# A change to a kernel

A Trainium2 kernel in raw Bass. Each change is traced through the code before it is run; then its result is given, and at the end why.

## The reference

~~~python
import numpy as np
import jax
import jax.numpy as jnp
def _softmax(x, axis=-1):
    return jax.nn.softmax(x, axis=axis)
def _gelu(x):
    return jax.nn.gelu(x, approximate=True)
def _silu(x):
    return jax.nn.silu(x)
def _sigmoid(x):
    return jax.nn.sigmoid(x)
def _layernorm(x, axis=-1, eps=1e-05):
    m = jnp.mean(x, axis=axis, keepdims=True)
    v = jnp.var(x, axis=axis, keepdims=True)
    return (x - m) / jnp.sqrt(v + eps)
def _scatter_add(tgt, idx, src, axis=0):
    return tgt.at[idx].add(src)
def _segment_sum(src, seg, n):
    return jax.ops.segment_sum(src, seg, n)
kernel_name = 'mk_adj_resnorm_d1_adj_r2_a5696c'
def setup_inputs(seed: int=0):
    np.random.seed(seed)
    _w = jnp.asarray
    def _rec_inputs():
        import jax
        import jax.numpy as jnp
        _gk = jax.random.key(seed)
        x = -0.0005207 + 1.001 * jax.random.normal(jax.random.fold_in(_gk, 1), (4096, 128), jnp.float32)
        _a = jax.random.bernoulli(jax.random.fold_in(_gk, 2), 0.000488281, (4096, 4096))
        _a = jnp.logical_or(_a, jnp.swapaxes(_a, -1, -2))
        _a = jnp.logical_or(_a, jnp.eye(4096, dtype=bool))
        _af = _a.astype(jnp.float32)
        _af = _af * jax.random.uniform(jax.random.fold_in(_gk, 3), (4096, 4096), jnp.float32, 0.05, 5.41998)
        adj = _af
        return (x, adj)
    x, adj = _rec_inputs()
    def _L0_gnn_setup():
        import jax, jax.numpy as jnp
        import numpy as np
        N = 4096
        C = 128
        key = jax.random.key(seed)
        k1, k2, k3 = jax.random.split(key, 3)
        x = jax.random.normal(k1, (N, C), dtype=jnp.float32)
        evals = jax.random.uniform(k2, (N,), dtype=jnp.float32)
        evecs = jax.random.normal(k3, (N, N), dtype=jnp.float32)
        t = jnp.ones((1,), dtype=jnp.float32)
        return {'x': x, 'evals': evals, 'evecs': evecs, 't': t}
    _L0_gnn_all = _L0_gnn_setup()
    _L0_gnn_in = {k: v for k, v in _L0_gnn_all.items() if k in ('evals', 't')}
    del _L0_gnn_all
    return {'x': x, 'adj': adj, 'L0_gnn_evals': _L0_gnn_in['evals'], 'L0_gnn_t': _L0_gnn_in['t']}
def reference(x, adj, L0_gnn_evals, L0_gnn_t):
    import jax
    import jax.numpy as jnp
    def _L0_gnn_ref(x, evals, evecs, t):
        import jax, jax.numpy as jnp
        import numpy as np
        N = 4096
        C = 128
        t_eff = jnp.clip(t[0], 1e-08, None)
        x_spec = jnp.einsum('nk,nc->kc', evecs, x)
        coefs = jnp.exp(-evals * t_eff)[:, None]
        out = jnp.einsum('nk,kc->nc', evecs, coefs * x_spec)
        return out
    x = _layernorm(x + _L0_gnn_ref(x, L0_gnn_evals, adj, L0_gnn_t), axis=-1)
    return x
_drawn_inputs = setup_inputs
def setup_inputs(seed=0):
    import zlib
    import numpy as np
    out = dict(_drawn_inputs(seed))
    spreads = {}
    factors = {}
    for name, (base, spread) in spreads.items():
        noise = np.random.default_rng([zlib.crc32(name.encode()), seed]).standard_normal(out[name].shape)
        drawn = base * np.exp(spread * noise) if base else spread * noise
        out[name] = jnp.asarray(drawn.astype(out[name].dtype))
    for name, factor in factors.items():
        out[name] = (out[name] * factor).astype(out[name].dtype)
    return out
~~~

## The kernel

This version passes the check below.

~~~python
from contextlib import ExitStack
import concourse.bass as bass
from concourse import mybir
F32 = mybir.dt.float32
F32R = mybir.dt.float32r
ALU = mybir.AluOpType
ACT = mybir.ActivationFunctionType
P = 128
W = 512
U = W // P
SLOTS = 16
EPS = 1e-5
T_MIN = 1e-8
def heat_layernorm(nc: bass.Bass, x: bass.AP, adj: bass.AP, evals: bass.AP, t: bass.AP, out: bass.AP):
    N, C = x.shape
    G = N // W
    B = N // W
    GROUPS = B * G
    LAG = G + 1
    KT = N // P
    TURNS = (GROUPS - LAG) // SLOTS
    LOOPED = TURNS * SLOTS
    assert C == P and N % W == 0 and SLOTS == 2 * G and B % 2 == 0
    x_rows = x.rearrange("(g p u) c -> g p u c", p=P, u=U)
    out_rows = out.rearrange("(g p u) c -> g p u c", p=P, u=U)
    adj_rows = adj.rearrange("(g p u) k -> g p u k", p=P, u=U)
    with ExitStack() as ctx:
        def sb(name, shape, dt=F32):
            return ctx.enter_context(nc.sbuf_tensor(name, shape, dt))
        def sem(name):
            return ctx.enter_context(nc.semaphore(name))
        adj_sb = sb("adj_sb", [P, SLOTS, U, W])
        x_hi = sb("x_hi", [P, G, U, C], F32R)
        x_lo = sb("x_lo", [P, G, U, C], F32R)
        acc = sb("acc", [P, G, W])
        a_hi = sb("a_hi", [P, 2, W], F32R)
        a_lo = sb("a_lo", [P, 2, W], F32R)
        at_hi = sb("at_hi", [P, 2, W], F32R)
        at_lo = sb("at_lo", [P, 2, W], F32R)
        y_sb = sb("y_sb", [P, W])
        s_hi = sb("s_hi", [P, 2, U, C], F32R)
        s_lo = sb("s_lo", [P, 2, U, C], F32R)
        ident = sb("ident", [P, P])
        evals_sb = sb("evals_sb", [KT, P])
        t_sb = sb("t_sb", [KT, 1])
        neg_t = sb("neg_t", [KT, 1])
        coef_rows = sb("coef_rows", [KT, P])
        coef = sb("coef", [P, KT])
        eps_sb = sb("eps_sb", [P, 1])
        stats = sb("stats", [P, U, 6])
        mean_var = sb("mean_var", [P, 2, U, 2])
        std = sb("std", [P, 2, U])
        rstd = sb("rstd", [P, 2, U])
        shift = sb("shift", [P, 2, U])
        y_ps = ctx.enter_context(nc.psum_tensor("y_ps", [P, 2, W], F32))
        o_ps = ctx.enter_context(nc.psum_tensor("o_ps", [P, 2, W], F32))
        at_ps = ctx.enter_context(nc.psum_tensor("at_ps", [P, U, W], F32))
        x_loaded = [sem(f"x_loaded{g}") for g in range(G)]
        adj_loaded = [sem(f"adj_loaded{k}") for k in range(SLOTS)]
        spectrum_loaded = sem("spectrum_loaded")
        out_stored = sem("out_stored")
        ident_zeroed = sem("ident_zeroed")
        ident_ready = sem("ident_ready")
        t_clipped = sem("t_clipped")
        t_ready = sem("t_ready")
        eps_ready = sem("eps_ready")
        coef_rows_ready = sem("coef_rows_ready")
        coef_transposed = sem("coef_transposed")
        coef_ready = sem("coef_ready")
        x_hi_ready = sem("x_hi_ready")
        x_lo_ready = sem("x_lo_ready")
        x_transposed = sem("x_transposed")
        a_hi_ready = sem("a_hi_ready")
        a_lo_ready_dve = sem("a_lo_ready_dve")
        a_lo_ready_pool = sem("a_lo_ready_pool")
        first_done = sem("first_done")
        at_transposed = sem("at_transposed")
        at_hi_ready = sem("at_hi_ready")
        at_lo_ready = sem("at_lo_ready")
        second_done = sem("second_done")
        acc_written = sem("acc_written")
        y_copied = sem("y_copied")
        y_transposed = sem("y_transposed")
        s_scaled = sem("s_scaled")
        s_hi_ready = sem("s_hi_ready")
        s_ready = sem("s_ready")
        rows_transposed = sem("rows_transposed")
        stats_ready = sem("stats_ready")
        mean_var_ready = sem("mean_var_ready")
        std_ready = sem("std_ready")
        rstd_ready = sem("rstd_ready")
        shift_ready = sem("shift_ready")
        rows_ready = sem("rows_ready")
        PROLOGUE = LAG * U
        def finished(i):
            return i - LAG - 1 - (GROUPS - G)
        def starts_block(i):
            return i % G == 0 and G <= i <= GROUPS
        block = ctx.enter_context(nc.Block())
        @block.sync
        def _(sp):
            def load(slot, g, b):
                return sp.dma_start(adj_sb[:, slot], adj_rows[g, :, :, bass.ts(b, W)]).then_inc(adj_loaded[slot], 16)
            for i in range(SLOTS):
                if i < G:
                    sp.dma_start(acc[:, i].rearrange("p (u c) -> p u c", u=U), x_rows[i]).then_inc(x_loaded[i], 16)
                load(i, i % G, i // G)
            with sp.Fori(0, GROUPS // SLOTS - 1) as turn:
                for v in range(SLOTS):
                    sp.wait_ge(at_transposed, turn * (SLOTS * U) + (v + 1) * U)
                    load(v, v % G, turn * 2 + (2 + v // G))
            for g in range(G):
                sp.wait_ge(rows_ready, U * (g + 1))
                sp.dma_start(out_rows[g], adj_sb[:, g, 0].rearrange("p (u c) -> p u c", u=U)).then_inc(out_stored, 16)
            sp.wait_ge(out_stored, 16 * G)
        @block.gpsimd
        def _(pool):
            pool.memset(ident[:], 0.0).then_inc(ident_zeroed, 1)
            pool.wait_ge(ident_zeroed, 1)
            pool.affine_select(out=ident[:], in_=ident[:], compare_op=ALU.not_equal, fill=1.0, base=0,
                               pattern=[[-1, P]], channel_multiplier=1).then_inc(ident_ready, 1)
            def split_low(n, at):
                pool.wait_ge(a_hi_ready, at + 1)
                pool.tensor_tensor(a_lo[:, n % 2], adj_sb[:, n // U % SLOTS, n % U], a_hi[:, n % 2].bitcast(F32),
                                   ALU.subtract).then_inc(a_lo_ready_pool, 1)
            with pool.Fori(0, TURNS) as turn:
                for n in range(PROLOGUE, PROLOGUE + SLOTS * U):
                    split_low(n, turn * (SLOTS * U) + n)
            for n in range(PROLOGUE + LOOPED * U, GROUPS * U):
                split_low(n, n)
        @block.scalar
        def _(act):
            act.dma_start(evals_sb[:], evals.rearrange("(k p) -> k p", p=P)).then_inc(spectrum_loaded, 16)
            act.dma_start(t_sb[:], t.rearrange("(a b) -> a b", a=1).to_broadcast([KT, 1])).then_inc(spectrum_loaded, 16)
            act.wait_ge(spectrum_loaded, 32)
            act.wait_ge(t_ready, 1)
            act.activation(coef_rows[:], evals_sb[:], ACT.Exp, scale=neg_t[:]).then_inc(coef_rows_ready, 1)
            def split_high(n, turn=0):
                i = n // U
                if n % U == 0:
                    act.wait_ge(adj_loaded[i % SLOTS], turn * 16 + 16 * (i // SLOTS + 1))
                if n >= 2:
                    act.wait_ge(first_done, turn * (SLOTS * U) + (n - 1))
                act.activation(a_hi[:, n % 2], adj_sb[:, i % SLOTS, n % U], ACT.Copy).then_inc(a_hi_ready, 1)
            def split_high_transposed(m, turn=0):
                act.wait_ge(at_transposed, turn * (SLOTS * U) + (m + 1))
                if m >= 2:
                    act.wait_ge(second_done, turn * (SLOTS * U) + (m - 1))
                act.activation(at_hi[:, m % 2], at_ps[:, m % U], ACT.Copy).then_inc(at_hi_ready, 1)
            def copy_y(b, turn=0):
                act.wait_ge(first_done, turn * (SLOTS * U) + G * U * (b + 1))
                if b >= 1:
                    act.wait_ge(s_ready, turn * 2 + b)
                act.activation(y_sb[:], y_ps[:, b % 2], ACT.Copy).then_inc(y_copied, 1)
            def split_s_high(b, turn=0):
                act.wait_ge(s_scaled, turn * 2 + (b + 1))
                if b >= 2:
                    act.wait_ge(second_done, turn * (SLOTS * U) + G * U * (b - 1))
                act.activation(s_hi[:, b % 2], y_sb[:].rearrange("p (u c) -> p u c", u=U), ACT.Copy).then_inc(s_hi_ready, 1)
            def step(i, turn=0):
                j = i - LAG
                for u in range(U):
                    if i < GROUPS:
                        split_high(i * U + u, turn)
                    if starts_block(i) and u == 1:
                        copy_y(i // G - 1, turn)
                    if j >= 0:
                        split_high_transposed(j * U + u, turn)
                    if starts_block(i) and u == 3:
                        split_s_high(i // G - 1, turn)
                    if u == 1 and finished(i) >= 1:
                        normalise(finished(i) - 1)
                    if u == 3 and finished(i) >= 0:
                        deviation(finished(i))
            def deviation(g):
                act.wait_ge(mean_var_ready, g + 1)
                if g >= 2:
                    act.wait_ge(rstd_ready, g - 1)
                act.activation(std[:, g % 2], mean_var[:, g % 2, :, 1], ACT.Sqrt, bias=eps_sb[:]).then_inc(std_ready, 1)
            def normalise(g):
                act.wait_ge(shift_ready, g + 1)
                for u in range(U):
                    act.activation(adj_sb[:, g, 0, u * C:(u + 1) * C], y_ps[:, g % 2, u * C:(u + 1) * C], ACT.Identity,
                                   scale=rstd[:, g % 2, u:u + 1], bias=shift[:, g % 2, u:u + 1]).then_inc(rows_ready, 1)
            for g in range(G):
                act.wait_ge(x_loaded[g], 16)
                act.activation(x_hi[:, g], acc[:, g].rearrange("p (u c) -> p u c", u=U), ACT.Copy).then_inc(x_hi_ready, 1)
                step(g)
            step(G)
            with act.Fori(0, TURNS) as turn:
                for i in range(LAG, LAG + SLOTS):
                    step(i, turn)
            act.wait_ge(eps_ready, 1)
            for i in range(LAG + LOOPED, GROUPS + LAG):
                step(i)
            normalise(G - 2)
            deviation(G - 1)
            normalise(G - 1)
        @block.vector
        def _(dve):
            dve.memset(eps_sb[:], EPS).then_inc(eps_ready, 1)
            dve.wait_ge(spectrum_loaded, 32)
            dve.tensor_scalar(neg_t[:], t_sb[:], T_MIN, -1.0, ALU.max, ALU.mult).then_inc(t_ready, 1)
            def split_low_transposed(m, turn=0):
                dve.wait_ge(at_hi_ready, turn * (SLOTS * U) + (m + 1))
                dve.tensor_tensor(at_lo[:, m % 2], at_ps[:, m % U], at_hi[:, m % 2].bitcast(F32),
                                  ALU.subtract).then_inc(at_lo_ready, 1)
            def accumulate(j, turn=0):
                dve.wait_ge(second_done, turn * (SLOTS * U) + U * (j + 1))
                dve.tensor_tensor(acc[:, j % G], o_ps[:, j % 2], acc[:, j % G], ALU.add).then_inc(acc_written, 1)
            def scale_s(b, turn=0):
                dve.wait_ge(y_transposed, turn * 2 + (b + 1))
                c = coef[:, bass.ds(turn * (2 * U) + b * U, U)].unsqueeze(2).to_broadcast([P, U, C])
                dve.tensor_tensor(y_sb[:].rearrange("p (u c) -> p u c", u=U),
                                  y_ps[:, b % 2].rearrange("p (u c) -> p u c", u=U), c, ALU.mult).then_inc(s_scaled, 1)
            def split_s_low(b, turn=0):
                dve.wait_ge(s_hi_ready, turn * 2 + (b + 1))
                dve.tensor_tensor(s_lo[:, b % 2], y_sb[:].rearrange("p (u c) -> p u c", u=U),
                                  s_hi[:, b % 2].bitcast(F32), ALU.subtract).then_inc(s_ready, 1)
            def step(i, turn=0):
                j = i - LAG
                for u in range(U):
                    m = j * U + u
                    if j >= 0 and m + 1 < GROUPS * U:
                        split_low_transposed(m + 1, turn)
                    if starts_block(i) and u == 2:
                        scale_s(i // G - 1, turn)
                    if starts_block(i) and u == 3:
                        split_s_low(i // G - 1, turn)
                    if u == 2 and finished(i) >= 0:
                        statistics(finished(i))
                    if u == 3 and finished(i) >= 0:
                        shift_and_scale(finished(i))
                if j >= 0:
                    accumulate(j, turn)
            def statistics(g):
                dve.wait_ge(rows_transposed, g + 1)
                for u in range(U):
                    dve.bn_stats(stats[:, u], y_ps[:, g % 2, u * C:(u + 1) * C]).then_inc(stats_ready, 1)
                dve.wait_ge(stats_ready, U * (g + 1))
                if g >= 2:
                    dve.wait_ge(std_ready, g - 1)
                for u in range(U):
                    last = dve.bn_aggr(mean_var[:, g % 2, u], stats[:, u])
                last.then_inc(mean_var_ready, 1)
            def shift_and_scale(g):
                dve.wait_ge(std_ready, g + 1)
                if g >= 2:
                    dve.wait_ge(rows_ready, U * (g - 1))
                dve.reciprocal(rstd[:, g % 2], std[:, g % 2]).then_inc(rstd_ready, 1)
                dve.wait_ge(rstd_ready, g + 1)
                dve.scalar_tensor_tensor(shift[:, g % 2], mean_var[:, g % 2, :, 0], -1.0, rstd[:, g % 2],
                                         ALU.mult, ALU.mult).then_inc(shift_ready, 1)
            for g in range(G):
                dve.wait_ge(x_hi_ready, g + 1)
                dve.tensor_tensor(x_lo[:, g], acc[:, g].rearrange("p (u c) -> p u c", u=U),
                                  x_hi[:, g].bitcast(F32), ALU.subtract).then_inc(x_lo_ready, 1)
                for n in range(g * U, (g + 1) * U):
                    dve.wait_ge(a_hi_ready, n + 1)
                    dve.tensor_tensor(a_lo[:, n % 2], adj_sb[:, g, n % U], a_hi[:, n % 2].bitcast(F32),
                                      ALU.subtract).then_inc(a_lo_ready_dve, 1)
                dve.wait_ge(x_transposed, g + 1)
                dve.wait_ge(x_lo_ready, g + 1)
                dve.tensor_copy(acc[:, g], at_ps[:, g % U]).then_inc(acc_written, 1)
                if g == 0:
                    dve.wait_ge(coef_transposed, 1)
                    dve.tensor_copy(coef[:], o_ps[:, 0, 0:KT]).then_inc(coef_ready, 1)
            for n in range(G * U, PROLOGUE):
                dve.wait_ge(a_hi_ready, n + 1)
                dve.tensor_tensor(a_lo[:, n % 2], adj_sb[:, n // U, n % U], a_hi[:, n % 2].bitcast(F32),
                                  ALU.subtract).then_inc(a_lo_ready_dve, 1)
            dve.wait_ge(coef_ready, 1)
            step(G)
            split_low_transposed(0)
            with dve.Fori(0, TURNS) as turn:
                for i in range(LAG, LAG + SLOTS):
                    step(i, turn)
            for i in range(LAG + LOOPED, GROUPS + LAG):
                step(i)
            statistics(G - 1)
            shift_and_scale(G - 1)
        @block.tensor
        def _(pe):
            pe.wait_ge(ident_ready, 1)
            def transpose_tiles(m):
                for u in range(U):
                    last = pe.transpose(at_ps[:, m % U, u * P:(u + 1) * P],
                                        adj_sb[:, m // U % SLOTS, u, m % U * P:(m % U + 1) * P], ident[:])
                last.then_inc(at_transposed, 1)
            def first_product(n, turn=0):
                i, y = n // U, y_ps[:, n // U // G % 2]
                g, u = i % G, n % U
                first, end = g == 0 and u == 0, g == G - 1 and u == U - 1
                pe.wait_ge(a_hi_ready, turn * (SLOTS * U) + (n + 1))
                if first and i // G >= 2:
                    pe.wait_ge(s_scaled, turn * 2 + (i // G - 1))
                pe.matmul(y, x_hi[:, g, u], a_hi[:, n % 2], start=first, stop=False)
                pe.matmul(y, x_lo[:, g, u], a_hi[:, n % 2], start=False, stop=False)
                if n < PROLOGUE:
                    pe.wait_ge(a_lo_ready_dve, n + 1)
                else:
                    pe.wait_ge(a_lo_ready_pool, turn * (SLOTS * U) + (n + 1 - PROLOGUE))
                pe.matmul(y, x_hi[:, g, u], a_lo[:, n % 2], start=False, stop=end).then_inc(first_done, 1)
            def second_product(m, turn=0):
                j, k, o = m // U, m % U, o_ps[:, m // U % 2]
                s = j // G % 2
                if k == 0:
                    if j % G == 0:
                        pe.wait_ge(s_ready, turn * 2 + (j // G + 1))
                    pe.wait_ge(acc_written, turn * SLOTS + (G + j - 1))
                pe.wait_ge(at_hi_ready, turn * (SLOTS * U) + (m + 1))
                pe.matmul(o, s_hi[:, s, k], at_hi[:, m % 2], start=k == 0, stop=False)
                pe.matmul(o, s_lo[:, s, k], at_hi[:, m % 2], start=False, stop=False)
                pe.wait_ge(at_lo_ready, turn * (SLOTS * U) + (m + 1))
                pe.matmul(o, s_hi[:, s, k], at_lo[:, m % 2], start=False, stop=k == U - 1).then_inc(second_done, 1)
            def transpose_y(b, turn=0):
                pe.wait_ge(y_copied, turn * 2 + (b + 1))
                for u in range(U):
                    last = pe.transpose(y_ps[:, b % 2, u * C:(u + 1) * C], y_sb[:, u * P:(u + 1) * P], ident[:])
                last.then_inc(y_transposed, 1)
            def step(i, turn=0):
                j = i - LAG
                for u in range(U):
                    m = j * U + u
                    if j >= 0 and m + 1 < GROUPS * U:
                        transpose_tiles(m + 1)
                    if i < GROUPS:
                        first_product(i * U + u, turn)
                    if starts_block(i) and u == 1:
                        transpose_y(i // G - 1, turn)
                    if j >= 0:
                        second_product(m, turn)
                    if u == 1 and finished(i) >= 0:
                        transpose_rows(finished(i))
            def transpose_rows(g):
                pe.wait_ge(acc_written, G + GROUPS - G + g + 1)
                if g >= 2:
                    pe.wait_ge(rows_ready, U * (g - 1))
                for u in range(U):
                    last = pe.transpose(y_ps[:, g % 2, u * C:(u + 1) * C], acc[:, g, u * P:(u + 1) * P], ident[:])
                last.then_inc(rows_transposed, 1)
            for g in range(G):
                pe.wait_ge(x_loaded[g], 16)
                if g >= U:
                    pe.wait_ge(acc_written, g - U + 1)
                for u in range(U):
                    last = pe.transpose(at_ps[:, g % U, u * P:(u + 1) * P], acc[:, g, u * C:(u + 1) * C], ident[:])
                last.then_inc(x_transposed, 1)
                if g == 0:
                    pe.wait_ge(coef_rows_ready, 1)
                    pe.transpose(o_ps[:, 0, 0:KT], coef_rows[:], ident[0:KT, 0:KT]).then_inc(coef_transposed, 1)
                pe.wait_ge(x_lo_ready, g + 1)
                step(g)
            step(G)
            pe.wait_ge(acc_written, U + 1)
            transpose_tiles(0)
            with pe.Fori(0, TURNS) as turn:
                for i in range(LAG, LAG + SLOTS):
                    step(i, turn)
            for i in range(LAG + LOOPED, GROUPS + LAG):
                step(i)
            transpose_rows(G - 1)
def kernel(x, adj, L0_gnn_evals, L0_gnn_t):
    import numpy as np
    from concourse import bacc
    from concourse.bass_utils import run_bass_kernel_spmd
    nc = bacc.Bacc("TRN2", target_bir_lowering=False, num_devices=1)
    given = {"x": x, "adj": adj, "evals": L0_gnn_evals, "t": L0_gnn_t}
    arrays = {name: np.ascontiguousarray(a) for name, a in given.items()}
    ins = [nc.dram_tensor(name, a.shape, mybir.dt.from_np(a.dtype), kind="ExternalInput").ap()
           for name, a in arrays.items()]
    out = nc.dram_tensor("out", arrays["x"].shape, F32, kind="ExternalOutput").ap()
    heat_layernorm(nc, *ins, out)
    return run_bass_kernel_spmd(nc, [arrays], core_ids=[0]).results[0]["out"]
~~~

## The check

Each version is built for the chip and then run in the instruction-level simulator with its race detector on. The run must end, and the outputs must be finite and agree with the reference within bounds. A version can fail by a data race, a semaphore race, a deadlock, NaN or inf, wrong values, a read of memory that it has not written, or a refusal by the build. The simulator fills memory that was never written with NaN and refuses most reads of bytes that still belong to an earlier tile.

## Change 1, to the kernel above

~~~diff
--- before.py
+++ after.py
@@ -33,10 +33,8 @@
         x_hi = sb("x_hi", [P, G, U, C], F32R)
         x_lo = sb("x_lo", [P, G, U, C], F32R)
         acc = sb("acc", [P, G, W])
-        a_hi = sb("a_hi", [P, 2, W], F32R)
-        a_lo = sb("a_lo", [P, 2, W], F32R)
-        at_hi = sb("at_hi", [P, 2, W], F32R)
-        at_lo = sb("at_lo", [P, 2, W], F32R)
+        hi = sb("hi", [P, 4, W], F32R)
+        lo = sb("lo", [P, 4, W], F32R)
         y_sb = sb("y_sb", [P, W])
         s_hi = sb("s_hi", [P, 2, U, C], F32R)
         s_lo = sb("s_lo", [P, 2, U, C], F32R)
@@ -92,6 +90,15 @@
         shift_ready = sem("shift_ready")
         rows_ready = sem("rows_ready")
         PROLOGUE = LAG * U
+        TAIL = (GROUPS - LAG) * U
+        def first_buffer(n):
+            return n % 4 if n < PROLOGUE else n % 2
+        def second_buffer(m):
+            return m % 4 if m >= TAIL else 2 + m % 2
+        def ahead(m):
+            return 2 if m >= TAIL else 1
+        def transposes_ahead(m):
+            return 3 if m >= TAIL else 1
         def finished(i):
             return i - LAG - 1 - (GROUPS - G)
         def starts_block(i):
@@ -121,7 +128,7 @@
                                pattern=[[-1, P]], channel_multiplier=1).then_inc(ident_ready, 1)
             def split_low(n, at):
                 pool.wait_ge(a_hi_ready, at + 1)
-                pool.tensor_tensor(a_lo[:, n % 2], adj_sb[:, n // U % SLOTS, n % U], a_hi[:, n % 2].bitcast(F32),
+                pool.tensor_tensor(lo[:, first_buffer(n)], adj_sb[:, n // U % SLOTS, n % U], hi[:, first_buffer(n)].bitcast(F32),
                                    ALU.subtract).then_inc(a_lo_ready_pool, 1)
             with pool.Fori(0, TURNS) as turn:
                 for n in range(PROLOGUE, PROLOGUE + SLOTS * U):
@@ -139,14 +146,22 @@
                 i = n // U
                 if n % U == 0:
                     act.wait_ge(adj_loaded[i % SLOTS], turn * 16 + 16 * (i // SLOTS + 1))
-                if n >= 2:
+                if n >= PROLOGUE:
                     act.wait_ge(first_done, turn * (SLOTS * U) + (n - 1))
-                act.activation(a_hi[:, n % 2], adj_sb[:, i % SLOTS, n % U], ACT.Copy).then_inc(a_hi_ready, 1)
+                elif n >= 4:
+                    act.wait_ge(first_done, n - 3)
+                act.activation(hi[:, first_buffer(n)], adj_sb[:, i % SLOTS, n % U], ACT.Copy).then_inc(a_hi_ready, 1)
             def split_high_transposed(m, turn=0):
                 act.wait_ge(at_transposed, turn * (SLOTS * U) + (m + 1))
-                if m >= 2:
+                if m == TAIL:
+                    act.wait_ge(first_done, GROUPS * U)
+                if m >= TAIL + 4:
+                    act.wait_ge(second_done, m - 3)
+                elif m >= TAIL:
+                    act.wait_ge(second_done, TAIL)
+                elif m >= 2:
                     act.wait_ge(second_done, turn * (SLOTS * U) + (m - 1))
-                act.activation(at_hi[:, m % 2], at_ps[:, m % U], ACT.Copy).then_inc(at_hi_ready, 1)
+                act.activation(hi[:, second_buffer(m)], at_ps[:, m % U], ACT.Copy).then_inc(at_hi_ready, 1)
             def copy_y(b, turn=0):
                 act.wait_ge(first_done, turn * (SLOTS * U) + G * U * (b + 1))
                 if b >= 1:
@@ -203,7 +218,7 @@
             dve.tensor_scalar(neg_t[:], t_sb[:], T_MIN, -1.0, ALU.max, ALU.mult).then_inc(t_ready, 1)
             def split_low_transposed(m, turn=0):
                 dve.wait_ge(at_hi_ready, turn * (SLOTS * U) + (m + 1))
-                dve.tensor_tensor(at_lo[:, m % 2], at_ps[:, m % U], at_hi[:, m % 2].bitcast(F32),
+                dve.tensor_tensor(lo[:, second_buffer(m)], at_ps[:, m % U], hi[:, second_buffer(m)].bitcast(F32),
                                   ALU.subtract).then_inc(at_lo_ready, 1)
             def accumulate(j, turn=0):
                 dve.wait_ge(second_done, turn * (SLOTS * U) + U * (j + 1))
@@ -221,8 +236,6 @@
                 j = i - LAG
                 for u in range(U):
                     m = j * U + u
-                    if j >= 0 and m + 1 < GROUPS * U:
-                        split_low_transposed(m + 1, turn)
                     if starts_block(i) and u == 2:
                         scale_s(i // G - 1, turn)
                     if starts_block(i) and u == 3:
@@ -231,6 +244,10 @@
                         statistics(finished(i))
                     if u == 3 and finished(i) >= 0:
                         shift_and_scale(finished(i))
+                    if m == TAIL:
+                        split_low_transposed(m + 1)
+                    if j >= 0 and m + ahead(m) < GROUPS * U:
+                        split_low_transposed(m + ahead(m), turn)
                 if j >= 0:
                     accumulate(j, turn)
             def statistics(g):
@@ -257,7 +274,7 @@
                                   x_hi[:, g].bitcast(F32), ALU.subtract).then_inc(x_lo_ready, 1)
                 for n in range(g * U, (g + 1) * U):
                     dve.wait_ge(a_hi_ready, n + 1)
-                    dve.tensor_tensor(a_lo[:, n % 2], adj_sb[:, g, n % U], a_hi[:, n % 2].bitcast(F32),
+                    dve.tensor_tensor(lo[:, first_buffer(n)], adj_sb[:, g, n % U], hi[:, first_buffer(n)].bitcast(F32),
                                       ALU.subtract).then_inc(a_lo_ready_dve, 1)
                 dve.wait_ge(x_transposed, g + 1)
                 dve.wait_ge(x_lo_ready, g + 1)
@@ -267,7 +284,7 @@
                     dve.tensor_copy(coef[:], o_ps[:, 0, 0:KT]).then_inc(coef_ready, 1)
             for n in range(G * U, PROLOGUE):
                 dve.wait_ge(a_hi_ready, n + 1)
-                dve.tensor_tensor(a_lo[:, n % 2], adj_sb[:, n // U, n % U], a_hi[:, n % 2].bitcast(F32),
+                dve.tensor_tensor(lo[:, first_buffer(n)], adj_sb[:, n // U, n % U], hi[:, first_buffer(n)].bitcast(F32),
                                   ALU.subtract).then_inc(a_lo_ready_dve, 1)
             dve.wait_ge(coef_ready, 1)
             step(G)
@@ -294,13 +311,13 @@
                 pe.wait_ge(a_hi_ready, turn * (SLOTS * U) + (n + 1))
                 if first and i // G >= 2:
                     pe.wait_ge(s_scaled, turn * 2 + (i // G - 1))
-                pe.matmul(y, x_hi[:, g, u], a_hi[:, n % 2], start=first, stop=False)
-                pe.matmul(y, x_lo[:, g, u], a_hi[:, n % 2], start=False, stop=False)
+                pe.matmul(y, x_hi[:, g, u], hi[:, first_buffer(n)], start=first, stop=False)
+                pe.matmul(y, x_lo[:, g, u], hi[:, first_buffer(n)], start=False, stop=False)
                 if n < PROLOGUE:
                     pe.wait_ge(a_lo_ready_dve, n + 1)
                 else:
                     pe.wait_ge(a_lo_ready_pool, turn * (SLOTS * U) + (n + 1 - PROLOGUE))
-                pe.matmul(y, x_hi[:, g, u], a_lo[:, n % 2], start=False, stop=end).then_inc(first_done, 1)
+                pe.matmul(y, x_hi[:, g, u], lo[:, first_buffer(n)], start=False, stop=end).then_inc(first_done, 1)
             def second_product(m, turn=0):
                 j, k, o = m // U, m % U, o_ps[:, m // U % 2]
                 s = j // G % 2
@@ -309,10 +326,10 @@
                         pe.wait_ge(s_ready, turn * 2 + (j // G + 1))
                     pe.wait_ge(acc_written, turn * SLOTS + (G + j - 1))
                 pe.wait_ge(at_hi_ready, turn * (SLOTS * U) + (m + 1))
-                pe.matmul(o, s_hi[:, s, k], at_hi[:, m % 2], start=k == 0, stop=False)
-                pe.matmul(o, s_lo[:, s, k], at_hi[:, m % 2], start=False, stop=False)
+                pe.matmul(o, s_hi[:, s, k], hi[:, second_buffer(m)], start=k == 0, stop=False)
+                pe.matmul(o, s_lo[:, s, k], hi[:, second_buffer(m)], start=False, stop=False)
                 pe.wait_ge(at_lo_ready, turn * (SLOTS * U) + (m + 1))
-                pe.matmul(o, s_hi[:, s, k], at_lo[:, m % 2], start=False, stop=k == U - 1).then_inc(second_done, 1)
+                pe.matmul(o, s_hi[:, s, k], lo[:, second_buffer(m)], start=False, stop=k == U - 1).then_inc(second_done, 1)
             def transpose_y(b, turn=0):
                 pe.wait_ge(y_copied, turn * 2 + (b + 1))
                 for u in range(U):
@@ -322,8 +339,11 @@
                 j = i - LAG
                 for u in range(U):
                     m = j * U + u
-                    if j >= 0 and m + 1 < GROUPS * U:
+                    if m == TAIL:
                         transpose_tiles(m + 1)
+                        transpose_tiles(m + 2)
+                    if j >= 0 and m + transposes_ahead(m) < GROUPS * U:
+                        transpose_tiles(m + transposes_ahead(m))
                     if i < GROUPS:
                         first_product(i * U + u, turn)
                     if starts_block(i) and u == 1:
~~~

### Trace

**Step 1. The hunks in order.**
- Buffers: `a_hi`/`at_hi` become `hi` with 4 slots, and `a_lo`/`at_lo` become `lo` with 4 slots.
- Helpers: `TAIL`, `first_buffer`, `second_buffer`, `ahead`, `transposes_ahead`.
- Pool `split_low`: indices into `lo`/`hi`.
- ACT `split_high`: the `first_done` wait is relaxed below `PROLOGUE`. `split_high_transposed`: new waits from `TAIL` on.
- DVE: renamed operands; `split_low_transposed` moves to the end of each `u` body and runs two ahead in the tail; the prologue splits are renamed.
- PE: renamed matmul operands; transposes run three ahead in the tail, into `at_ps` bank `m % U`.

**Step 2. Constants and legality.** G=8, GROUPS=64, LAG=9, U=4, PROLOGUE=36, TURNS=3, LOOPED=48, TAIL=55·4=220. First products end at n=255 (i=63). Tail m=220..255 is i=64..72, all in the unrolled code. Inside the `Fori` bodies the static m is 0..63 and n is 36..99, so no tail branch fires there. Turns shift m and n by 64, which is even, so `% 2` agrees. Four pairs of F32R buffers become two of double size: SBUF use is equal. Dtypes, engines and start partitions are unchanged. In `step(G)`, j=-1 gives m=-4..-1; `j >= 0` and `m == TAIL` keep the new calls out.

**Step 3. Prologue: is `hi[n % 4]` overwritten early?** n=0..3 take fresh slots. n=4 waits `first_done` ≥ 1, so product 0 is complete; n=35 waits 32, so product 31 is complete. Each product's third matmul reads `lo` and follows `a_lo_ready_dve` n+1, so DVE's read of the old `hi` slot is also over. DVE's write of `lo[n % 4]` waits for `a_hi_ready` n+1, which ACT raised only after that same `first_done`. Both buffers are covered.

**Step 4. Prologue into loop.** n=36 writes `hi[0]`, last used by n=32; its wait is `first_done` ≥ 35. n=37 writes `hi[1]`, last used by n=33, after 36. m=0 writes `hi[2]`, last used by n=34: ACT has already passed `first_done` ≥ 35 in the same u=0 body. m=1 writes `hi[3]` (n=35) after ACT passed 36 for n=37. `lo[2]` and `lo[3]` follow `at_hi_ready` 1 and 2, hence the same waits. Pool's first write, `lo[0]` for n=36, follows `a_hi_ready` 37, so product 32 is done.

**Step 5. Middle of the loop.** First products hold slots 0,1 and second products 2,3. `split_high` n waits n-1, which covers product n-2; `split_high_transposed` m waits m-1, which covers product m-2. The slot sets are disjoint.

**Step 6. Does the tail take slots 0 and 1 too early?** m=220→0, 221→1, 222→2, 223→3. At m=220 ACT waits `first_done` ≥ 256, so every reader of slots 0,1 is over, Pool's reads included, since product n follows `a_lo_ready_pool`. It also waits `second_done` ≥ 220, so products 218 (slot 2) and 219 (slot 3) are over. m=224 waits 221, which covers product 220 on slot 0; m=255 waits 252, which covers 251 on slot 3. DVE's `lo` writes come after the matching `at_hi_ready`.

**Step 7. Does a transpose three ahead hit a PSUM bank still being read?** At m=220 PE issues 221, 222, 223 into banks 1, 2, 3, whose previous tiles are 217, 218, 219. Before that, `second_product(219)` waited `at_hi_ready` ≥ 220 and `at_lo_ready` ≥ 220: ACT and DVE have finished reading tile 219. At m=221 tile 224 goes to bank 0 after `at_lo_ready` ≥ 221. At m=252 tile 255 goes to bank 3 after 252, so tile 251 is read out. The Trainium skill's PSUM page makes any two engines in one bank and quadrant a collision; the pair of waits separates them. Tile 220 comes from m=219, then 221 to 255 once each, in order, so the `at_transposed` counts hold.

**Step 8. Are the `adj_sb` tiles loaded and still intact?** Groups 55..63 sit in slots 7..15. PE has waited `a_hi_ready` 256 by m=220, and ACT raised that after the `adj_loaded` waits. `normalise(g)` writes slots 0..7; slot 7 is written last, long after tiles 220..223 were transposed. SP's last load waits for `at_transposed` 192, before the tail.

**Step 9. Can the moved DVE split deadlock a block start?** Loop, i starting a block: after u=0 and u=1, DVE owes splits up to 4j+2. At u=2 `scale_s` needs `transpose_y`, which PE reaches after `second_product(4j)`; split 4j came from the previous step. PE reaches u=2 with product 4j+1, whose split came at u=0. ACT's u=3 transposed split 4j+3 precedes `split_s_high`, so DVE's u=2 split does not need `split_s_low`. At u=3 `split_s_low` then finds `s_hi_ready`, and split 4j+4 follows. No cycle.

**Step 10. The same at i=64, two ahead.** DVE's u=3 slot at i=63 asks for split 220: ACT needs `first_done` 256 and product 219, whose split ran at m=218. Then u=0 runs splits 221, 222; ACT gets there past `copy_y(7)`, which needs only `first_done` 256 and `s_ready` 7. u=1: 223, ahead of `split_s_high(7)` on ACT. u=2: `scale_s(7)`, then 224, which lies behind `split_s_high(7)` on ACT; `s_scaled` 8 has been raised first. u=3: `split_s_low(7)`, then 225, needing product 221, whose split 221 ran at u=0. `accumulate(55)` needs products to 223, all split.

**Step 11. Normalisation steps, i=66+g.** At u=2 DVE runs `statistics(g)` before split 4j+4; ACT's `deviation(g)`, ahead of 4j+4, gets its `mean_var_ready`. At u=3 `shift_and_scale(g)` precedes split 4j+5. The next u=0 split, 4j+6, lies behind `normalise(g)` on ACT, whose `shift_ready` was already raised. `transpose_rows(g)` needs `acc_written` 65+g, i.e. `accumulate(j-1)` from the previous step. The last split is m=253→255; 254 and 255 add none. The order matters and is kept.

**Step 12. Weighing.** No read lacks a writer and no count drifts. The riskiest new access is ACT's write of `hi[0]` and `hi[1]` at m=220, 221, slots that first products own; `act.wait_ge(first_done, GROUPS * U)` closes it. Next is tile m+3 into the bank of tile m-1, closed by `at_lo_ready` in `second_product(m-1)`. The forecast is that the version passes; the remaining doubt is an ordering missed in the tail.

Verdict before the run: it passes the check (chance of passing: 94 in 100).

### Result

The version passed the check.

## Why change 1 passed

A near version deadlocked:

~~~text
DeadlockException: Deadlock detected!
simulate(): machine quiescent with 17 timeline(s) still parked — deadlock:
  core 0 I-1397: parked on SemWait { wait: SyncWait { sync_type: semaphore, id: 148, ant_name: Some("s_scaled"), wait_mode: sem_ge_imm, wait_value: Some(8), wait_reg: None }, receive_overhead_ns: 4 }
  core 0 I-2085: parked on SemWait { wait: SyncWait { sync_type: semaphore, id: 142, ant_name: Some("at_hi_ready"), wait_mode: sem_ge_imm, wait_value: Some(225), wait_reg: None }, receive_overhead_ns: 7 }
[cut]
~~~

From that version to this one:

~~~diff
--- before.py
+++ after.py
@@ -237,8 +237,4 @@
                 for u in range(U):
                     m = j * U + u
-                    if m == TAIL:
-                        split_low_transposed(m + 1)
-                    if j >= 0 and m + ahead(m) < GROUPS * U:
-                        split_low_transposed(m + ahead(m), turn)
                     if starts_block(i) and u == 2:
                         scale_s(i // G - 1, turn)
@@ -249,4 +245,8 @@
                     if u == 3 and finished(i) >= 0:
                         shift_and_scale(finished(i))
+                    if m == TAIL:
+                        split_low_transposed(m + 1)
+                    if j >= 0 and m + ahead(m) < GROUPS * U:
+                        split_low_transposed(m + ahead(m), turn)
                 if j >= 0:
                     accumulate(j, turn)
~~~

The easiest break is the two-ahead split on the vector queue at `i`=64, where `m` = 220..223 and `starts_block` holds. At `u`=2 it asks for `split_low_transposed(224)`, which waits for `at_hi_ready` 225. ACT raises that in step 65, behind `split_s_high(7)`, whose wait is `act.wait_ge(s_scaled, turn * 2 + (b + 1))`, that is 8. Only `scale_s(7)` supplies the eighth increment.

In this version the split block stands after `scale_s` and `split_s_low`, so `scale_s(7)` is issued first and ACT goes on. In the near version the block stood at the head of the `u` body: the vector queue parked on tile 224 with `scale_s(7)` behind it. The message shows both ends: `s_scaled` 8, which only `split_s_high(7)` asks for, and `at_hi_ready` 225, likely the vector wait, since `second_product(224)` first waits for `s_ready` 8. The deciding rule, that a queue passes its waits in program order, is read from the code and fits the message.

The old one-ahead order was safe: at `u`=2 it needed only tile `4j+3`, which ACT copies before `split_s_high`. The shared slots are closed by `act.wait_ge(first_done, GROUPS * U)` and `act.wait_ge(second_done, TAIL)`.

On a chip. No chip run of this version is shown, and a pass in the simulator leaves that open.

The trace in hindsight. Step 10 decided it: it puts `scale_s(7)` before split 224 and notes that 224 "lies behind `split_s_high(7)` on ACT", which is the near version's cycle.

Step 5 is false in "`split_high_transposed` m waits m-1": the code tests `m >= 2` on the static index, so `m` = 0 and 1 of turns 1 and 2 wait for no `second_done`. What covers them is `at_transposed`: PE issues tile 64 before `second_product(63)` but after product 62, and tile 65 after product 63, and the Trainium skill states that matmuls complete in program order.

The result settles, for the simulator, the doubt about a missed tail ordering.

To carry over. When a queue is made to run further ahead, find for each step whether the awaited item on the other engine lies behind an instruction that needs something still later in this queue; check the steps that carry extra work, such as the block start at `i`=64.
